# A change to a kernel

A Trainium2 kernel in Tile for eight cores. Each change is traced through the code before it is run; then its result is given, and at the end why.

## The inputs

From the reference program:

~~~python
kernel_name = 'mk_seq_preln_d1_jaxref_r8_724a04'
_drawn_inputs = setup_float32
def setup_float32(seed: int=0):
    np.random.seed(seed)
    _w = jnp.asarray
    def _L0_attn_setup():
        import jax, jax.numpy as jnp
        import numpy as np
        B, S, D, H = (4, 1024, 128, 16)
        HD = D // H
        def elu_feature_map(x):
            return jax.nn.elu(x) + 1.0
        key = jax.random.key(0)
        k1, k2, k3 = jax.random.split(key, 3)
        x = jax.random.normal(k1, (B, S, D), dtype=jnp.float32)
        w_qkv = jax.random.normal(k2, (3 * D, D), dtype=jnp.float32) * D ** (-0.5)
        w_out = jax.random.normal(k3, (D, D), dtype=jnp.float32) * D ** (-0.5)
        return {'x': x, 'w_qkv': w_qkv, 'w_out': w_out}
    _L0_attn_in = _L0_attn_setup()
    def _L0_ffn_setup():
        import jax, jax.numpy as jnp
        import numpy as np
        import math
        B, S, H, I, E = (4, 256, 128, 512, 8)
        TOP_K = 2
        CAPACITY_FACTOR = 1.25
        key = jax.random.key(0)
        k1, k2, k3, k4, k5 = jax.random.split(key, 5)
        x = jax.random.normal(k1, (B, S, H), dtype=jnp.float32)
        W_router = jax.random.normal(k2, (E, H), dtype=jnp.float32) * (1.0 / math.sqrt(H))
        b_router = jnp.zeros((E,), dtype=jnp.float32)
        experts_inter = jax.random.normal(k3, (E, H, I), dtype=jnp.float32) * 0.02
        experts_out = jax.random.normal(k4, (E, I, H), dtype=jnp.float32) * 0.02
        return {'x': x, 'W_router': W_router, 'b_router': b_router, 'experts_inter': experts_inter, 'experts_out': experts_out}
    _L0_ffn_in = _L0_ffn_setup()
    _d = {'L0_attn_x': _L0_attn_in['x'], 'L0_attn_w_qkv': _L0_attn_in['w_qkv'], 'L0_attn_w_out': _L0_attn_in['w_out'], 'L0_ffn_W_router': _L0_ffn_in['W_router'], 'L0_ffn_b_router': _L0_ffn_in['b_router'], 'L0_ffn_experts_inter': _L0_ffn_in['experts_inter'], 'L0_ffn_experts_out': _L0_ffn_in['experts_out']}
    _x0 = _d['L0_attn_x']
    _d['L0_attn_x'] = jax.random.normal(jax.random.fold_in(jax.random.key(0), 1), (8, 1024, 128), dtype=_x0.dtype)
    del _x0
    return _d
def setup_float32(seed=0):
    import zlib
    import numpy as np
    out = dict(_drawn_inputs(seed))
    spreads = {'L0_ffn_b_router': (0.0, 0.8)}
    factors = {'L0_ffn_experts_inter': 2.682}
    for name, (base, spread) in spreads.items():
        noise = np.random.default_rng([zlib.crc32(name.encode()), seed]).standard_normal(out[name].shape)
        drawn = base * np.exp(spread * noise) if base else spread * noise
        out[name] = jnp.asarray(drawn.astype(out[name].dtype))
    for name, factor in factors.items():
        out[name] = (out[name] * factor).astype(out[name].dtype)
    return out
def setup_inputs():
    return {k: jnp.asarray(v).astype(jnp.bfloat16) for k, v in setup_float32(0).items()}
~~~

## The kernel

This version passes the check below.

~~~python
import concourse.bass as bass
import concourse.tile as tile
from concourse import mybir
from concourse.libnrt import PhysicalAddress, get_dma_mask_from_physical, logical_to_physical_core_id
BF = mybir.dt.bfloat16
F32 = mybir.dt.float32
ACTF = mybir.ActivationFunctionType
OP = mybir.AluOpType
AX = mybir.AxisListType
P = 128
NT = 8
D = 128
E = 8
C = 4
CAP = 1280.0
SHARD = ("core_a", "core_b", "hbm")
GROUP = [list(range(8))]
def input_shard_spec():
    return {"L0_attn_x": (SHARD, None, None)}
def rank_phys(arm, rank):
    return logical_to_physical_core_id(arm.logical - arm.logical % 8 + rank)
def kernel(tc, ins, outs):
    nc = tc.nc
    x_in = ins["L0_attn_x"]
    wqkv_in = ins["L0_attn_w_qkv"]
    wout_in = ins["L0_attn_w_out"]
    wr_in = ins["L0_ffn_W_router"]
    br_in = ins["L0_ffn_b_router"]
    w1_in = ins["L0_ffn_experts_inter"]
    w2_in = ins["L0_ffn_experts_out"]
    out = outs[0]
    with (
        tc.tile_pool(name="const", bufs=1) as const,
        tc.tile_pool(name="act", bufs=1) as sb,
        tc.tile_pool(name="hid", bufs=6) as hid,
        tc.tile_pool(name="psum", bufs=1, space=bass.MemoryType.PSUM) as pp,
    ):
        x = sb.tile([P, NT, D], BF, name="x")
        xv = x_in[0].rearrange("(p j) d -> p j d", j=NT)
        nc.sync.dma_start(out=x[:, 0:4, :], in_=xv[:, 0:4, :])
        nc.scalar.dma_start(out=x[:, 4:8, :], in_=xv[:, 4:8, :])
        nc.scalar.preload_act_table_set("natural_log_exp_and_others")
        wq_nat = const.tile([P, 3, D], BF, name="wq_nat")
        nc.sync.dma_start(out=wq_nat[:], in_=wqkv_in.rearrange("(c p) d -> p c d", p=P))
        wo_nat = const.tile([P, D], BF, name="wo_nat")
        nc.sync.dma_start(out=wo_nat[:], in_=wout_in[:, :])
        wr_nat = const.tile([E, D], BF, name="wr_nat")
        nc.sync.dma_start(out=wr_nat[:], in_=wr_in[:, :])
        br = const.tile([P, E], BF, name="br")
        nc.sync.dma_start(out=br[:], in_=br_in[None, :].broadcast_to([P, E]))
        w1 = const.tile([P, E, 512], BF, name="w1")
        w2 = const.tile([P, E, C, D], BF, name="w2")
        for e in range(0, E, 2):
            nc.sync.dma_start(out=w1[:, e:e + 2, :], in_=w1_in[e:e + 2].rearrange("e d i -> d e i"))
            nc.sync.dma_start(out=w2[:, e:e + 2, :, :], in_=w2_in[e:e + 2].rearrange("e (p c) d -> p e c d", c=C))
        ones = const.tile([P, P], BF, name="ones")
        nc.vector.memset(ones[:], 1.0)
        eps = const.tile([P, 1], F32, name="eps")
        nc.vector.memset(eps[:], 1e-5)
        tiny = const.tile([P, 1], F32, name="tiny")
        nc.vector.memset(tiny[:], 1e-30)
        neg1 = const.tile([P, 1], F32, name="neg1")
        nc.vector.memset(neg1[:], -1.0)
        one8 = const.tile([E, 8], F32, name="one8")
        nc.vector.memset(one8[:], 1.0)
        ident = const.tile([P, P], BF, name="ident")
        nc.gpsimd.affine_select(out=ident[:], in_=ones[:], compare_op=OP.is_equal, fill=0.0, base=0,
                                pattern=[[-1, P]], channel_multiplier=1)
        cent = const.tile([P, P], BF, name="cent")
        bm = const.tile([P, 16, 8], BF, name="bm")
        nc.gpsimd.affine_select(out=bm[:], in_=ones[:].rearrange("p (a b) -> p a b", b=8), compare_op=OP.is_ge,
                                fill=0.0, base=0, pattern=[[-8, 16], [0, 8]], channel_multiplier=1)
        nc.gpsimd.affine_select(out=bm[:], in_=bm[:], compare_op=OP.is_ge, fill=0.0, base=7,
                                pattern=[[8, 16], [0, 8]], channel_multiplier=-1)
        bmf = bm[:].rearrange("p a b -> p (a b)")
        tri = const.tile([P, P], BF, name="tri")
        nc.gpsimd.affine_select(out=tri[:], in_=ones[:], compare_op=OP.is_gt, fill=0.0, base=0,
                                pattern=[[1, P]], channel_multiplier=-1)
        tie = const.tile([P, E], F32, name="tie")
        nc.gpsimd.iota(tie[:], pattern=[[-1, E]], base=0, channel_multiplier=0, allow_small_or_imprecise_dtypes=True)
        brt = const.tile([P, E], F32, name="brt")
        before = const.tile([E, 8], F32, name="before")
        nc.gpsimd.affine_select(out=before[:], in_=one8[:], compare_op=OP.is_gt, fill=0.0, base=0,
                                pattern=[[1, 8]], channel_multiplier=-1)
        mybefore = const.tile([E, P], F32, name="mybefore")
        sel9 = sb.tile([P, NT + 1, E], BF, name="sel9")
        nc.gpsimd.memset(sel9[:, 0, :], 0.0)
        pid = nc.vector.partition_id()
        order = tc.manual_schedule(engines={mybir.EngineType.PE, mybir.EngineType.Activation, mybir.EngineType.DVE})
        order.__enter__()
        acc = sb.tile([P, NT, D], F32, name="acc")
        xT2 = sb.tile([P, NT, P], BF, name="xT2")
        wrT = const.tile([P, E], BF, name="wrT")
        def bank(b, shape, dt, name):
            return pp.tile(shape, dt, name=name, offset=2048 * b)
        wT_ps = bank(0, [P, 3 * D + E], BF, "wT_ps")
        tp = [None, None]
        tp[0] = bank(1, [P, 4, P], BF, "tp0")
        k_ps = [bank(2, [P, 4, D], F32, "k0"), bank(3, [P, 4, D], F32, "k1")]
        q_ps = [bank(5, [P, 512], F32, "q0"), bank(6, [P, 512], F32, "q1")]
        xt_ps = [bank(4, [P, 4, P], F32, "xt0"), bank(7, [P, 4, P], F32, "xt1")]
        half = [slice(0, 4), slice(4, 8)]
        for t in (k_ps[0], k_ps[1], q_ps[0], q_ps[1]):
            nc.tensor.matmul(t[:], lhsT=ones[0:1, :], rhs=ones[0:1, None, :].broadcast_to([1, 4, P]), start=True,
                             stop=False)
        xh = sb.tile([P, NT, D], BF, name="xh")
        xT = sb.tile([P, NT, P], BF, name="xT")
        st = sb.tile([P, NT, 6], F32, name="st")
        mv = sb.tile([P, NT, 2], F32, name="mv")
        rs = sb.tile([P, NT], F32, name="rs")
        nb = sb.tile([P, NT], F32, name="nb")
        def rstd(mv, rs, sl):
            nc.scalar.activation(out=rs[:, sl], in_=mv[:, sl, 1], func=ACTF.Ln, bias=eps[:])
            nc.scalar.activation(out=rs[:, sl], in_=rs[:, sl], func=ACTF.Exp, scale=-0.5)
        def apply(h, engines):
            for k, eng in enumerate(engines):
                j = 4 * h + k
                if eng == "a":
                    nc.scalar.activation(out=xh[:, j, :], in_=x[:, j, :], func=ACTF.Identity,
                                         scale=rs[:, j:j + 1], bias=nb[:, j:j + 1])
                elif eng != " ":
                    (nc.vector if eng == "v" else nc.gpsimd).tensor_scalar(
                        out=xh[:, j, :], in0=x[:, j, :], scalar1=mv[:, j, 0:1], scalar2=rs[:, j:j + 1],
                        op0=OP.subtract, op1=OP.mult)
        mh = sb.tile([P, NT], BF, name="mh")
        ml = sb.tile([P, NT], BF, name="ml")
        mhf = sb.tile([P, NT], F32, name="mhf")
        def minus_mean(h):
            sl = half[h]
            nc.gpsimd.tensor_scalar(out=mh[:, sl], in0=mv[:, sl, 0], scalar1=-1.0, scalar2=None, op0=OP.mult)
            nc.gpsimd.tensor_tensor(out=mhf[:, sl], in0=mv[:, sl, 0], in1=mh[:, sl], op=OP.add)
            nc.gpsimd.tensor_scalar(out=ml[:, sl], in0=mhf[:, sl], scalar1=-1.0, scalar2=None, op0=OP.mult)
        def centre(h):
            for m in (mh, ml):
                for j in range(4):
                    nc.tensor.matmul(xt_ps[h][:, j, :], lhsT=m[:, 4 * h + j:4 * h + j + 1].broadcast_to([P, P]),
                                     rhs=ident[:], start=False, stop=False)
        def bn(js):
            for j in js:
                nc.vector.bn_stats(out=st[:, j, :], in_=x[:, j, :])
        def aggr(js):
            for j in js:
                nc.vector.bn_aggr(out=mv[:, j, :], in_=st[:, j, :])
        kf = sb.tile([P, NT, D], BF, name="kf")
        ke = sb.tile([P, NT, D], BF, name="ke")
        qT = sb.tile([P, 2, 512], BF, name="qT")
        qe = sb.tile([P, 2, 512], BF, name="qe")
        wT = const.tile([P, 3, D], BF, name="wT")
        wo = const.tile([P, 2, D], BF, name="wo")
        bn(range(4))
        aggr(range(4))
        rstd(mv, rs, half[0])
        minus_mean(0)
        for h in range(2):
            for j in range(4):
                nc.tensor.matmul(xt_ps[h][:, j, :], lhsT=x[:, 4 * h + j, :], rhs=ident[:],
                                 start=(j == 0), stop=False)
        for c in range(3):
            nc.tensor.transpose(wT_ps[:, c * D:(c + 1) * D], wq_nat[:, c, :], ident[:])
        nc.tensor.transpose(wT_ps[:, 3 * D:], wr_nat[:], ident[0:E, 0:E])
        bn(range(4, 7))
        nc.vector.scalar_tensor_tensor(out=nb[:, half[0]], in0=mv[:, half[0], 0], scalar=-1.0, in1=rs[:, half[0]],
                                       op0=OP.mult, op1=OP.mult)
        apply(0, "vvap")
        nc.scalar.copy(out=wT[:], in_=wT_ps[:, 0:3 * D].rearrange("p (c d) -> p c d", c=3))
        nc.scalar.copy(out=wrT[:], in_=wT_ps[:, 3 * D:])
        centre(0)
        bn([7])
        aggr(range(4, 8))
        rstd(mv, rs, half[1])
        for j in range(4):
            nc.tensor.transpose(tp[0][:, j, :], xh[:, j, :], ident[:])
        nc.vector.tensor_copy(out=xT[:, 0:4, :], in_=tp[0][:])
        apply(1, "vvvp")
        minus_mean(1)
        for j in range(4):
            nc.tensor.matmul(k_ps[0][:, j, :], lhsT=xT[:, j, :], rhs=wT[:, 1, :], start=False, stop=(j == 3))
        nc.tensor.matmul(q_ps[0][:], lhsT=wT[:, 0, :], rhs=xT[:, half[0], :], start=False, stop=True)
        def kexp(h):
            nc.scalar.activation(out=ke[:, half[h], :], in_=k_ps[h][:], func=ACTF.Exp, bias=neg1[:])
        def kfeat(h):
            nc.vector.scalar_tensor_tensor(out=kf[:, half[h], :], in0=ke[:, half[h], :], scalar=1.0,
                                           in1=k_ps[h][:], op0=OP.min, op1=OP.max)
        def qexp(h):
            nc.scalar.activation(out=qe[:, h, :], in_=q_ps[h][:], func=ACTF.Exp, bias=neg1[:])
        def qfeat(h):
            nc.vector.scalar_tensor_tensor(out=qT[:, h, :], in0=qe[:, h, :], scalar=1.0, in1=q_ps[h][:],
                                           op0=OP.min, op1=OP.max)
        kexp(0)
        kfeat(0)
        tp[1] = bank(0, [P, 4, P], BF, "tp1")
        for j in range(4):
            nc.tensor.transpose(tp[1][:, j, :], xh[:, 4 + j, :], ident[:])
        nc.scalar.copy(out=xT[:, 4:8, :], in_=tp[1][:])
        wo_ps = bank(1, [P, 2, D], F32, "wo_ps")
        nc.vector.tensor_scalar(out=cent[:], in0=ident[:], scalar1=1.0 / D, scalar2=None, op0=OP.subtract)
        nc.tensor.matmul(wo_ps[:, 0, :], lhsT=wo_nat[:], rhs=ident[:], start=True, stop=True)
        nc.tensor.matmul(wo_ps[:, 1, :], lhsT=wo_nat[:], rhs=cent[:], start=True, stop=True)
        nc.vector.tensor_copy(out=wo[:], in_=wo_ps[:])
        qexp(0)
        qfeat(0)
        for j in range(4):
            nc.tensor.matmul(k_ps[1][:, j, :], lhsT=xT[:, 4 + j, :], rhs=wT[:, 1, :], start=False, stop=(j == 3))
        nc.tensor.matmul(q_ps[1][:], lhsT=wT[:, 0, :], rhs=xT[:, half[1], :], start=False, stop=True)
        kexp(1)
        kfeat(1)
        qexp(1)
        gt_ps = bank(1, [P, D], F32, "gt_ps")
        ks_ps = bank(2, [P, 2, D], F32, "ks_ps")
        def ksum(js):
            for j in js:
                nc.tensor.matmul(ks_ps[:, 0, :], lhsT=kf[:, j, :], rhs=ones[:], start=(j == 0), stop=(j == NT - 1))
        def kx(js):
            for j in js:
                nc.tensor.matmul(gt_ps[:], lhsT=xh[:, j, :], rhs=kf[:, j, :], start=(j == 0), stop=(j == NT - 1))
        ksum(range(4))
        kx(range(4))
        ksum(range(4, 8))
        kx(range(4, 8))
        kvb = sb.tile([P, D], BF, name="kvb")
        ksb = sb.tile([P, D], BF, name="ksb")
        gt = sb.tile([P, D], BF, name="gt")
        nc.vector.tensor_mul(out=ksb[:], in0=ks_ps[:, 0, :], in1=bmf)
        qfeat(1)
        nc.scalar.copy(out=gt[:], in_=gt_ps[:])
        den_ps = [bank(0, [P, 512], F32, "den0"), bank(1, [P, 512], F32, "den1")]
        nc.tensor.matmul(den_ps[0][:], lhsT=ksb[:], rhs=qT[:, 0, :], start=True, stop=True)
        nc.tensor.matmul(ks_ps[:, 1, :], lhsT=gt[:], rhs=wT[:, 2, :], start=True, stop=True)
        nc.vector.tensor_mul(out=kvb[:], in0=ks_ps[:, 1, :], in1=bmf)
        nc.tensor.matmul(den_ps[1][:], lhsT=ksb[:], rhs=qT[:, 1, :], start=True, stop=True)
        num_ps = [bank(2, [P, 512], F32, "num0"), bank(3, [P, 512], F32, "num1")]
        den = sb.tile([P, 2, 512], F32, name="den")
        aT = sb.tile([P, NT, P], BF, name="aT")
        y_ps = [bank(5, [P, 4, D], F32, "y0"), bank(6, [P, 4, D], F32, "y1")]
        for h in range(2):
            nc.tensor.matmul(num_ps[h][:], lhsT=kvb[:], rhs=qT[:, h, :], start=True, stop=True)
            nc.scalar.activation(out=den[:, h, :], in_=den_ps[h][:], func=ACTF.Ln, bias=tiny[:])
            nc.scalar.activation(out=den[:, h, :], in_=den[:, h, :], func=ACTF.Exp, scale=-1.0)
            nc.vector.scalar_tensor_tensor(out=aT[:, half[h], :].rearrange("p a b -> p (a b)"),
                                           in0=den[:, h, :], scalar=1e6, in1=num_ps[h][:],
                                           op0=OP.min, op1=OP.mult)
        centre(1)
        for h in range(2):
            nc.tensor.matmul(y_ps[h][:], lhsT=ident[:], rhs=x[:, half[h], :], start=True, stop=False)
        sq = sb.tile([P, NT, P], BF, name="sq")
        for h in range(2):
            nc.tensor.matmul(xt_ps[h][:], lhsT=wo[:, 1, :], rhs=aT[:, half[h], :], start=False, stop=True)
            if h == 0:
                nc.scalar.copy(out=xT2[:, half[h], :], in_=xt_ps[h][:])
            else:
                nc.vector.tensor_copy(out=xT2[:, half[h], :], in_=xt_ps[h][:])
            nc.vector.tensor_mul(out=sq[:, half[h], :], in0=xT2[:, half[h], :], in1=xT2[:, half[h], :])
            for j in range(4):
                nc.tensor.matmul(y_ps[h][:, j, :], lhsT=aT[:, 4 * h + j, :], rhs=wo[:, 0, :], start=False,
                                 stop=(j == 3))
        nc.vector.tensor_copy(out=acc[:, half[0], :], in_=y_ps[0][:])
        tiles_of = [(0, 4), (4, 6), (6, 8)]
        y = [sb.tile([P, t1_ - t0_, D], BF, name=f"y{g}") for g, (t0_, t1_) in enumerate(tiles_of)]
        units = [(e, g) for g in range(len(tiles_of)) for e in range(E)]
        hts, ops = {}, {}
        gate = sb.tile([P, NT, E], F32, name="gate")
        nrelu, nop = [0], [0]
        def hp_tile():
            nrelu[0] += 1
            return bank(2 * (nrelu[0] % 2), [P, 1024], F32, f"hp{nrelu[0]}")
        def small(shape, name):
            return bank(4, shape, F32, name)
        def layer1(u, part, dve_every=6):
            e, g = units[u]
            t0_, t1_ = tiles_of[g]
            n = (t1_ - t0_) * P
            if part == 0:
                hts[u] = hid.tile([P, C, n], BF, name=f"ht{u}", tag="ht")
            ht = hts[u]
            if n <= 256:
                if part:
                    return
                c0, step, pitch = 0, 4, n
            else:
                c0, step, pitch = 2 * part, 2, 512
            hp = hp_tile()
            hv = hp[:, 0:step * pitch].rearrange("p (k n) -> p k n", k=step)[:, :, 0:n]
            for k in range(step):
                nc.tensor.matmul(hv[:, k, :], lhsT=w1[:, e, c0 + k:512:C], rhs=xT2[:, t0_:t1_, :],
                                 start=True, stop=True)
            if dve_every is None:
                late.append((ht[:, c0:c0 + step, :], hv))
            elif dve_every and nrelu[0] % dve_every == 0:
                nc.vector.tensor_scalar(out=ht[:, c0:c0 + step, :], in0=hv, scalar1=0.0, scalar2=None, op0=OP.max)
            else:
                nc.scalar.activation(out=ht[:, c0:c0 + step, :], in_=hv, func=ACTF.Relu)
        late = []
        def relu1(u):
            o, i = late.pop(0)
            nc.scalar.activation(out=o, in_=i, func=ACTF.Relu)
        def layer2(u, part):
            e, g = units[u]
            t0_, t1_ = tiles_of[g]
            nt = t1_ - t0_
            if part == 0:
                ops[u] = bank(5 + nop[0] % 3, [P, nt, D], F32, f"op{u}")
                nop[0] += 1
            for j in range(0, nt // 2) if part == 0 else range(nt // 2, nt):
                for c in range(C):
                    nc.tensor.matmul(ops[u][:, j, :], lhsT=hts[u][:, c, j * P:(j + 1) * P], rhs=w2[:, e, c, :],
                                     start=(c == 0), stop=(c == C - 1))
        def combine(u):
            e, g = units[u]
            t0_, t1_ = tiles_of[g]
            for j in range(t1_ - t0_):
                jj = t0_ + j
                dst = y[g][:, j, :] if e == E - 1 else acc[:, jj, :]
                nc.vector.scalar_tensor_tensor(out=dst, in0=ops[u][:, j, :], scalar=gate[:, jj, e:e + 1],
                                               in1=acc[:, jj, :], op0=OP.mult, op1=OP.add)
        def bc(ap):
            return ap.broadcast_to([P, NT, E])
        lg = sb.tile([P, NT, E], F32, name="lg")
        top = sb.tile([P, NT, 8], F32, name="top")
        thr2 = sb.tile([P, NT, 1], F32, name="thr2")
        sel = sel9[:, 1:NT + 1, :]
        nsel = sb.tile([P, E], BF, name="nsel")
        rs2 = sb.tile([P, NT], F32, name="rs2")
        nc.vector.scalar_tensor_tensor(out=brt[:], in0=tie[:], scalar=4e-6, in1=br[:], op0=OP.mult, op1=OP.add)
        nc.vector.tensor_copy(out=mybefore[:], in_=before[:, bass.ds(pid, 1)].broadcast_to([E, P]))
        layer1(0, 0, 0)
        layer1(0, 1, None)
        lg_ps = small([P, NT, E + 1], "lg_ps")
        for j in range(NT):
            nc.tensor.matmul(lg_ps[:, j, 0:E], lhsT=xT2[:, j, :], rhs=wrT[:], start=True, stop=True)
            nc.tensor.matmul(lg_ps[:, j, E:E + 1], lhsT=sq[:, j, :], rhs=ones[:, 0:1], start=True, stop=True)
        nc.scalar.activation(out=rs2[:], in_=lg_ps[:, :, E], func=ACTF.Ln, scale=1.0 / D, bias=eps[:])
        nc.scalar.activation(out=rs2[:], in_=rs2[:], func=ACTF.Exp, scale=-0.5)
        relu1(0)
        rsb = rs2[:, :, None].broadcast_to([P, NT, E])
        nc.vector.tensor_tensor(out=lg[:], in0=lg_ps[:, :, 0:E], in1=rsb, op=OP.mult)
        nc.vector.tensor_tensor(out=lg[:], in0=lg[:], in1=brt[:, None, :].broadcast_to([P, NT, E]), op=OP.add)
        for j in range(NT):
            nc.vector.max(out=top[:, j, :], in_=lg[:, j, :])
        nc.vector.scalar_tensor_tensor(out=thr2[:], in0=top[:, :, 0:1], scalar=-87.3, in1=top[:, :, 1:2],
                                       op0=OP.add, op1=OP.max)
        nc.vector.tensor_tensor(out=sel, in0=lg[:], in1=bc(thr2[:]), op=OP.is_ge)
        with nc.allow_low_precision("counts up to 8 are exact"):
            nc.vector.tensor_reduce(out=nsel[:], in_=sel.rearrange("p j e -> p e j"), axis=AX.X, op=OP.add)
        layer1(1, 0, 0)
        layer2(0, 0)
        cnt_ps = small([P, E], "cnt_ps")
        nc.tensor.matmul(cnt_ps[0:1, :], lhsT=ones[:, 0:1], rhs=nsel[:], start=True, stop=True)
        cnt = sb.tile([1, E], F32, name="cnt")
        nc.vector.tensor_copy(out=cnt[:], in_=cnt_ps[0:1, :])
        nc.vector.tensor_copy(out=acc[:, half[1], :], in_=y_ps[1][:])
        allc = sb.tile([E, E], F32, name="allc")
        with tc.collective(replica_groups=GROUP, shared_outs=[allc[:]], sems=1) as cc:
            (recv,) = cc.sems
            n = cc.remote_dma_broadcast_einops(allc[:], cnt[:], remote_sem=recv, repeat="R p f -> S (R p) f")
            cc.wait_inc(recv, n if isinstance(n, int) else 16, acquire=[allc[:]])
        ex = sb.tile([P, NT, E], F32, name="ex")
        nc.vector.tensor_tensor(out=lg[:], in0=lg[:], in1=bc(top[:, :, 0:1]), op=OP.subtract)
        nc.scalar.activation(out=ex[:], in_=lg[:], func=ACTF.Exp)
        layer1(1, 1, 0)
        layer2(0, 1)
        layer1(2, 0, 0)
        pos_ps = small([P, NT, E], "pos_ps")
        nc.tensor.matmul(pos_ps[:], lhsT=tri[:], rhs=nsel[:, None, :].broadcast_to([P, NT, E]), start=True, stop=False)
        for k in range(NT - 1, 1, -1):
            nc.tensor.matmul(pos_ps[:, k:NT, :], lhsT=ident[:], rhs=sel[:, 0:NT - k, :], start=False, stop=False)
        nc.tensor.matmul(pos_ps[:], lhsT=ident[:], rhs=sel9[:, 0:NT, :], start=False, stop=True)
        ssum = sb.tile([P, NT, 1], F32, name="ssum")
        nc.vector.tensor_reduce(out=ssum[:, :, 0], in_=ex[:], axis=AX.X, op=OP.add)
        nc.vector.reciprocal(out=ssum[:], in_=ssum[:])
        nc.vector.tensor_tensor(out=ssum[:, :, 0], in0=ssum[:, :, 0], in1=rs2[:], op=OP.mult)
        nc.vector.tensor_tensor(out=ex[:], in0=ex[:], in1=sel, op=OP.mult)
        nc.vector.tensor_tensor(out=ex[:], in0=ex[:], in1=bc(ssum[:]), op=OP.mult)
        posx = sb.tile([P, NT, E], F32, name="posx")
        nc.vector.tensor_copy(out=posx[:], in_=pos_ps[:])
        layer2(1, 0)
        layer1(2, 1, 0)
        layer2(1, 1)
        layer1(3, 0, 0)
        base_ps = small([P, E], "base_ps")
        nc.tensor.matmul(base_ps[:], lhsT=mybefore[:], rhs=allc[:], start=True, stop=True)
        nc.vector.tensor_tensor(out=posx[:], in0=posx[:], in1=base_ps[:, None, :].broadcast_to([P, NT, E]), op=OP.add)
        nc.vector.scalar_tensor_tensor(out=gate[:], in0=posx[:], scalar=CAP, in1=ex[:], op0=OP.is_lt, op1=OP.mult)
        layer1(3, 1, 0)
        combine(0)
        combine(1)
        every = [sb.tile([P, 8, (t1_ - t0_) * D], BF, name=f"every{g}") for g, (t0_, t1_) in enumerate(tiles_of)]
        def to_rank0(cc, g):
            t0_, t1_ = tiles_of[g]
            recv = cc.sems[g]
            ov = out.rearrange("r (p j) d -> p r j d", j=NT)[:, :, t0_:t1_, :]
            for arm in tc.SwitchCoreId([mybir.EngineType.Pool, mybir.EngineType.SP], n=128):
                rank = arm.logical % 8
                phys = [rank_phys(arm, r) for r in range(8)]
                masks = [get_dma_mask_from_physical(phys[r], phys[0]) for r in range(8)]
                if rank:
                    to = PhysicalAddress.from_phys(phys[0])
                    cc.remote_dma(every[g][:, rank, :], y[g][:].rearrange("p j d -> p (j d)"), remote_sem=recv,
                                  pid=to.pnc, routing_id=to.rid, dma_engine_mask=masks[rank])
                else:
                    if g == 0:
                        cc.wait_entry_barrier(synchronizes=[t[:] for t in every])
                    cc.wait_inc(recv, sum(bin(m).count("1") for m in masks[1:]), acquire=[every[g][:]])
                    nc.sync.dma_start(out=ov[:, 0], in_=y[g][:])
                    nc.sync.dma_start(out=ov[:, 1:8].rearrange("p r j d -> p r (j d)"), in_=every[g][:, 1:8, :])
        with tc.collective(replica_groups=GROUP, shared_outs=[t[:] for t in every], sems=len(tiles_of)) as cc:
            for u in range(2, len(units)):
                for part in range(2):
                    if u + 2 < len(units):
                        layer1(u + 2, part)
                    layer2(u, part)
                combine(u)
                if u % E == E - 1:
                    to_rank0(cc, u // E)
        order.__exit__(None, None, None)
~~~

## The check

Each version is built for the chip and then run in the instruction-level simulator with its race detector on. The run must end, and the outputs must be finite and agree with the reference within bounds. A version can fail by a data race, a semaphore race, a deadlock, NaN or inf, wrong values, a read of memory that it has not written, or a refusal by the build. The simulator fills memory that was never written with NaN and refuses most reads of bytes that still belong to an earlier tile. Tile gives a tile its slot at its first write; tiles of one tag take their slots in the order in which the code first writes them, while other ready work may be reordered; a deadlock over slots is found when the kernel is built.

## Change 1, to the kernel above

~~~diff
--- before.py
+++ after.py
@@ -57,8 +57,6 @@
         nc.vector.memset(ones[:], 1.0)
         eps = const.tile([P, 1], F32, name="eps")
         nc.vector.memset(eps[:], 1e-5)
-        tiny = const.tile([P, 1], F32, name="tiny")
-        nc.vector.memset(tiny[:], 1e-30)
         neg1 = const.tile([P, 1], F32, name="neg1")
         nc.vector.memset(neg1[:], -1.0)
         one8 = const.tile([E, 8], F32, name="one8")
@@ -67,6 +65,7 @@
         nc.gpsimd.affine_select(out=ident[:], in_=ones[:], compare_op=OP.is_equal, fill=0.0, base=0,
                                 pattern=[[-1, P]], channel_multiplier=1)
         cent = const.tile([P, P], BF, name="cent")
+        nc.vector.tensor_scalar(out=cent[:], in0=ident[:], scalar1=1.0 / D, scalar2=None, op0=OP.subtract)
         bm = const.tile([P, 16, 8], BF, name="bm")
         nc.gpsimd.affine_select(out=bm[:], in_=ones[:].rearrange("p (a b) -> p a b", b=8), compare_op=OP.is_ge,
                                 fill=0.0, base=0, pattern=[[-8, 16], [0, 8]], channel_multiplier=1)
@@ -131,6 +130,7 @@
             nc.gpsimd.tensor_tensor(out=mhf[:, sl], in0=mv[:, sl, 0], in1=mh[:, sl], op=OP.add)
             nc.gpsimd.tensor_scalar(out=ml[:, sl], in0=mhf[:, sl], scalar1=-1.0, scalar2=None, op0=OP.mult)
         def centre(h):
+            minus_mean(h)
             for m in (mh, ml):
                 for j in range(4):
                     nc.tensor.matmul(xt_ps[h][:, j, :], lhsT=m[:, 4 * h + j:4 * h + j + 1].broadcast_to([P, P]),
@@ -150,7 +150,6 @@
         bn(range(4))
         aggr(range(4))
         rstd(mv, rs, half[0])
-        minus_mean(0)
         for h in range(2):
             for j in range(4):
                 nc.tensor.matmul(xt_ps[h][:, j, :], lhsT=x[:, 4 * h + j, :], rhs=ident[:],
@@ -161,18 +160,18 @@
         bn(range(4, 7))
         nc.vector.scalar_tensor_tensor(out=nb[:, half[0]], in0=mv[:, half[0], 0], scalar=-1.0, in1=rs[:, half[0]],
                                        op0=OP.mult, op1=OP.mult)
-        apply(0, "vvap")
+        apply(0, "vvav")
         nc.scalar.copy(out=wT[:], in_=wT_ps[:, 0:3 * D].rearrange("p (c d) -> p c d", c=3))
         nc.scalar.copy(out=wrT[:], in_=wT_ps[:, 3 * D:])
-        centre(0)
         bn([7])
         aggr(range(4, 8))
         rstd(mv, rs, half[1])
         for j in range(4):
             nc.tensor.transpose(tp[0][:, j, :], xh[:, j, :], ident[:])
         nc.vector.tensor_copy(out=xT[:, 0:4, :], in_=tp[0][:])
-        apply(1, "vvvp")
-        minus_mean(1)
+        apply(1, "vvva")
+        nc.vector.scalar_tensor_tensor(out=brt[:], in0=tie[:], scalar=4e-6, in1=br[:], op0=OP.mult, op1=OP.add)
+        nc.vector.tensor_copy(out=mybefore[:], in_=before[:, bass.ds(pid, 1)].broadcast_to([E, P]))
         for j in range(4):
             nc.tensor.matmul(k_ps[0][:, j, :], lhsT=xT[:, j, :], rhs=wT[:, 1, :], start=False, stop=(j == 3))
         nc.tensor.matmul(q_ps[0][:], lhsT=wT[:, 0, :], rhs=xT[:, half[0], :], start=False, stop=True)
@@ -193,12 +192,12 @@
             nc.tensor.transpose(tp[1][:, j, :], xh[:, 4 + j, :], ident[:])
         nc.scalar.copy(out=xT[:, 4:8, :], in_=tp[1][:])
         wo_ps = bank(1, [P, 2, D], F32, "wo_ps")
-        nc.vector.tensor_scalar(out=cent[:], in0=ident[:], scalar1=1.0 / D, scalar2=None, op0=OP.subtract)
         nc.tensor.matmul(wo_ps[:, 0, :], lhsT=wo_nat[:], rhs=ident[:], start=True, stop=True)
         nc.tensor.matmul(wo_ps[:, 1, :], lhsT=wo_nat[:], rhs=cent[:], start=True, stop=True)
         nc.vector.tensor_copy(out=wo[:], in_=wo_ps[:])
         qexp(0)
         qfeat(0)
+        centre(0)
         for j in range(4):
             nc.tensor.matmul(k_ps[1][:, j, :], lhsT=xT[:, 4 + j, :], rhs=wT[:, 1, :], start=False, stop=(j == 3))
         nc.tensor.matmul(q_ps[1][:], lhsT=wT[:, 0, :], rhs=xT[:, half[1], :], start=False, stop=True)
@@ -234,26 +233,26 @@
         y_ps = [bank(5, [P, 4, D], F32, "y0"), bank(6, [P, 4, D], F32, "y1")]
         for h in range(2):
             nc.tensor.matmul(num_ps[h][:], lhsT=kvb[:], rhs=qT[:, h, :], start=True, stop=True)
-            nc.scalar.activation(out=den[:, h, :], in_=den_ps[h][:], func=ACTF.Ln, bias=tiny[:])
+            nc.scalar.activation(out=den[:, h, :], in_=den_ps[h][:], func=ACTF.Ln)
             nc.scalar.activation(out=den[:, h, :], in_=den[:, h, :], func=ACTF.Exp, scale=-1.0)
             nc.vector.scalar_tensor_tensor(out=aT[:, half[h], :].rearrange("p a b -> p (a b)"),
                                            in0=den[:, h, :], scalar=1e6, in1=num_ps[h][:],
                                            op0=OP.min, op1=OP.mult)
         centre(1)
-        for h in range(2):
+        sq = sb.tile([P, NT, P], BF, name="sq")
+        def x1t(h):
+            nc.tensor.matmul(xt_ps[h][:], lhsT=wo[:, 1, :], rhs=aT[:, half[h], :], start=False, stop=True)
+            nc.scalar.copy(out=xT2[:, half[h], :], in_=xt_ps[h][:])
+            nc.vector.tensor_mul(out=sq[:, half[h], :], in0=xT2[:, half[h], :], in1=xT2[:, half[h], :])
+        def x1(h):
             nc.tensor.matmul(y_ps[h][:], lhsT=ident[:], rhs=x[:, half[h], :], start=True, stop=False)
-        sq = sb.tile([P, NT, P], BF, name="sq")
-        for h in range(2):
-            nc.tensor.matmul(xt_ps[h][:], lhsT=wo[:, 1, :], rhs=aT[:, half[h], :], start=False, stop=True)
-            if h == 0:
-                nc.scalar.copy(out=xT2[:, half[h], :], in_=xt_ps[h][:])
-            else:
-                nc.vector.tensor_copy(out=xT2[:, half[h], :], in_=xt_ps[h][:])
-            nc.vector.tensor_mul(out=sq[:, half[h], :], in0=xT2[:, half[h], :], in1=xT2[:, half[h], :])
             for j in range(4):
                 nc.tensor.matmul(y_ps[h][:, j, :], lhsT=aT[:, 4 * h + j, :], rhs=wo[:, 0, :], start=False,
                                  stop=(j == 3))
-        nc.vector.tensor_copy(out=acc[:, half[0], :], in_=y_ps[0][:])
+            nc.vector.tensor_copy(out=acc[:, half[h], :], in_=y_ps[h][:])
+        x1t(0)
+        x1t(1)
+        order.__exit__(None, None, None)
         tiles_of = [(0, 4), (4, 6), (6, 8)]
         y = [sb.tile([P, t1_ - t0_, D], BF, name=f"y{g}") for g, (t0_, t1_) in enumerate(tiles_of)]
         units = [(e, g) for g in range(len(tiles_of)) for e in range(E)]
@@ -283,16 +282,10 @@
             for k in range(step):
                 nc.tensor.matmul(hv[:, k, :], lhsT=w1[:, e, c0 + k:512:C], rhs=xT2[:, t0_:t1_, :],
                                  start=True, stop=True)
-            if dve_every is None:
-                late.append((ht[:, c0:c0 + step, :], hv))
-            elif dve_every and nrelu[0] % dve_every == 0:
+            if dve_every and nrelu[0] % dve_every == 0:
                 nc.vector.tensor_scalar(out=ht[:, c0:c0 + step, :], in0=hv, scalar1=0.0, scalar2=None, op0=OP.max)
             else:
                 nc.scalar.activation(out=ht[:, c0:c0 + step, :], in_=hv, func=ACTF.Relu)
-        late = []
-        def relu1(u):
-            o, i = late.pop(0)
-            nc.scalar.activation(out=o, in_=i, func=ACTF.Relu)
         def layer2(u, part):
             e, g = units[u]
             t0_, t1_ = tiles_of[g]
@@ -320,17 +313,12 @@
         sel = sel9[:, 1:NT + 1, :]
         nsel = sb.tile([P, E], BF, name="nsel")
         rs2 = sb.tile([P, NT], F32, name="rs2")
-        nc.vector.scalar_tensor_tensor(out=brt[:], in0=tie[:], scalar=4e-6, in1=br[:], op0=OP.mult, op1=OP.add)
-        nc.vector.tensor_copy(out=mybefore[:], in_=before[:, bass.ds(pid, 1)].broadcast_to([E, P]))
-        layer1(0, 0, 0)
-        layer1(0, 1, None)
         lg_ps = small([P, NT, E + 1], "lg_ps")
         for j in range(NT):
             nc.tensor.matmul(lg_ps[:, j, 0:E], lhsT=xT2[:, j, :], rhs=wrT[:], start=True, stop=True)
             nc.tensor.matmul(lg_ps[:, j, E:E + 1], lhsT=sq[:, j, :], rhs=ones[:, 0:1], start=True, stop=True)
         nc.scalar.activation(out=rs2[:], in_=lg_ps[:, :, E], func=ACTF.Ln, scale=1.0 / D, bias=eps[:])
         nc.scalar.activation(out=rs2[:], in_=rs2[:], func=ACTF.Exp, scale=-0.5)
-        relu1(0)
         rsb = rs2[:, :, None].broadcast_to([P, NT, E])
         nc.vector.tensor_tensor(out=lg[:], in0=lg_ps[:, :, 0:E], in1=rsb, op=OP.mult)
         nc.vector.tensor_tensor(out=lg[:], in0=lg[:], in1=brt[:, None, :].broadcast_to([P, NT, E]), op=OP.add)
@@ -341,13 +329,10 @@
         nc.vector.tensor_tensor(out=sel, in0=lg[:], in1=bc(thr2[:]), op=OP.is_ge)
         with nc.allow_low_precision("counts up to 8 are exact"):
             nc.vector.tensor_reduce(out=nsel[:], in_=sel.rearrange("p j e -> p e j"), axis=AX.X, op=OP.add)
-        layer1(1, 0, 0)
-        layer2(0, 0)
         cnt_ps = small([P, E], "cnt_ps")
         nc.tensor.matmul(cnt_ps[0:1, :], lhsT=ones[:, 0:1], rhs=nsel[:], start=True, stop=True)
         cnt = sb.tile([1, E], F32, name="cnt")
         nc.vector.tensor_copy(out=cnt[:], in_=cnt_ps[0:1, :])
-        nc.vector.tensor_copy(out=acc[:, half[1], :], in_=y_ps[1][:])
         allc = sb.tile([E, E], F32, name="allc")
         with tc.collective(replica_groups=GROUP, shared_outs=[allc[:]], sems=1) as cc:
             (recv,) = cc.sems
@@ -356,9 +341,6 @@
         ex = sb.tile([P, NT, E], F32, name="ex")
         nc.vector.tensor_tensor(out=lg[:], in0=lg[:], in1=bc(top[:, :, 0:1]), op=OP.subtract)
         nc.scalar.activation(out=ex[:], in_=lg[:], func=ACTF.Exp)
-        layer1(1, 1, 0)
-        layer2(0, 1)
-        layer1(2, 0, 0)
         pos_ps = small([P, NT, E], "pos_ps")
         nc.tensor.matmul(pos_ps[:], lhsT=tri[:], rhs=nsel[:, None, :].broadcast_to([P, NT, E]), start=True, stop=False)
         for k in range(NT - 1, 1, -1):
@@ -372,17 +354,12 @@
         nc.vector.tensor_tensor(out=ex[:], in0=ex[:], in1=bc(ssum[:]), op=OP.mult)
         posx = sb.tile([P, NT, E], F32, name="posx")
         nc.vector.tensor_copy(out=posx[:], in_=pos_ps[:])
-        layer2(1, 0)
-        layer1(2, 1, 0)
-        layer2(1, 1)
-        layer1(3, 0, 0)
         base_ps = small([P, E], "base_ps")
         nc.tensor.matmul(base_ps[:], lhsT=mybefore[:], rhs=allc[:], start=True, stop=True)
         nc.vector.tensor_tensor(out=posx[:], in0=posx[:], in1=base_ps[:, None, :].broadcast_to([P, NT, E]), op=OP.add)
         nc.vector.scalar_tensor_tensor(out=gate[:], in0=posx[:], scalar=CAP, in1=ex[:], op0=OP.is_lt, op1=OP.mult)
-        layer1(3, 1, 0)
-        combine(0)
-        combine(1)
+        for h in range(2):
+            x1(h)
         every = [sb.tile([P, 8, (t1_ - t0_) * D], BF, name=f"every{g}") for g, (t0_, t1_) in enumerate(tiles_of)]
         def to_rank0(cc, g):
             t0_, t1_ = tiles_of[g]
@@ -403,12 +380,13 @@
                     nc.sync.dma_start(out=ov[:, 0], in_=y[g][:])
                     nc.sync.dma_start(out=ov[:, 1:8].rearrange("p r j d -> p r (j d)"), in_=every[g][:, 1:8, :])
         with tc.collective(replica_groups=GROUP, shared_outs=[t[:] for t in every], sems=len(tiles_of)) as cc:
-            for u in range(2, len(units)):
+            for part in range(4):
+                layer1(part // 2, part % 2, 0)
+            for u in range(len(units)):
                 for part in range(2):
                     if u + 2 < len(units):
-                        layer1(u + 2, part)
+                        layer1(u + 2, part, 6 if u > 2 else 0)
                     layer2(u, part)
                 combine(u)
                 if u % E == E - 1:
                     to_rank0(cc, u // E)
-        order.__exit__(None, None, None)
~~~

### Trace

1. Hunks in order.
- `tiny` and its memset are removed.
- `cent` is built on DVE right after `ident`.
- `minus_mean(h)` now runs inside `centre(h)`, and its two separate calls go. This touches `mh`, `ml`, `mhf`.
- `apply(0, "vvap")` becomes `"vvav"`, and `centre(0)` leaves that place. `apply(1, "vvvp")` becomes `"vvva"`. `brt` and `mybefore` are written here.
- `centre(0)` stands after `qfeat(0)`.
- The denominator `Ln` loses `bias=tiny[:]`.
- `x1t` and `x1` are split (banks 4, 7 and 5, 6), and `order.__exit__` moves up to follow `x1t(1)`.
- `late` and `relu1` are removed, and the layer calls interleaved with the router go.
- `x1(0)`, `x1(1)` follow `gate`. Units 0 and 1 are opened inside the second collective, and the loop starts at 0.

2. `tiny`. Does any use remain? The only reader was `bias=tiny[:]`, which is gone. Can `Ln` now see zero? `qT` and `kf` are min(exp(z), 1) max (z+1), where the ones matmul supplies the +1. Both are positive for inputs of this size, and the block-masked `ksb` sums 1024 positive `kf` rows per feature. Every denominator is a sum of positive products, so the logarithm is finite. Other activations, such as the `Exp` with `scale=-0.5`, already pass no bias.

3. `cent`. It reads `ident`, written by the `affine_select` directly above, and is first read by the second `wo_ps` matmul. Writer precedes reader; both operands are SBUF.

4. `centre`. For h=0 its first trip writes `mh[:, 0:4]`, `mhf`, `ml` on GpSimd from `mv[:, 0:4, 0]`, which `aggr(range(4))` wrote. The matmuls then read column `4 * h + j`, columns 0 to 3. For h=1, `aggr(range(4, 8))` wrote `mv`, and columns 4 to 7 are read. All operands are SBUF, legal for GpSimd. Does the later place disturb bank 4 or 7? The `x` matmuls set `start=(j == 0)` there; nothing else writes those banks until `x1t`, whose matmul has `start=False, stop=True`. The Trainium skill states that only a first matmul clears the written bits, so the sum survives.

5. `apply(0, "vvav")`. Positions k=0,1,3 use DVE with `mv[:, j, 0:1]` and `rs[:, j:j + 1]`. Position k=2 is ACT with j=2 and reads `nb[:, 2:3]`. The line above, `out=nb[:, half[0]]`, writes columns 0 to 3. That closes the first half.

6. `apply(1, "vvva")`. Positions k=0,1,2 give j=4,5,6 on DVE, reading `mv` and `rs`, both written for `half[1]` by `aggr(range(4, 8))` and `rstd(mv, rs, half[1])`. Position k=3 gives j = 4*1+3 = 7, on the branch `if eng == "a"`:
`nc.scalar.activation(out=xh[:, j, :], ..., scale=rs[:, j:j + 1], bias=nb[:, j:j + 1])`.
This reads `nb[:, 7:8]`. Who writes that column? `nb` is `sb.tile([P, NT], F32, name="nb")`, shape [128, 8], with no memset. Its one writer is the `scalar_tensor_tensor` with `out=nb[:, half[0]]`, and `half[0]` is `slice(0, 4)`. Before the change, `"vvvp"` sent j=7 to GpSimd, which takes the mean from `mv` and never touches `nb`. The diff adds no write of `nb[:, half[1]]`; its added DVE lines after `apply(1, ...)` write `brt` and `mybefore`. Columns 4 to 7 are therefore never written on any schedule.

7. Consequence. The simulator holds NaN in those bytes. ACT computes func(scale * in + bias), so all 128 elements per partition of `xh[:, 7, :]` would take the NaN bias. From there `tp[1]` transposes it into `xT[:, 7, :]`, and `k_ps[1]` and `q_ps[1]` follow. The unwritten read comes first, on every core.

8. `brt` and `mybefore`. `tie` comes from the iota, `br` from its DMA, `before` from the `affine_select`, `pid` from the register read; all stand earlier. Both first readers are in the router. No gap.

9. `x1` moved behind `gate`. Banks 5 and 6 held `q0` and `q1`, last read by `qfeat`. `y0` must be taken before `op0`, since `combine` needs `acc` copied from `y_ps`. Could `op0` take bank 5 first and block `y0`? The inputs of `x1` (`x`, `ident`, `aT`, `wo`) are ready no later than `xT2`, which `layer1(0, ...)` needs, and `x1` comes earlier in code. `op0` must further wait for `ht0`. No cycle is visible, though how ready work is picked is not fully printed. `x1(h)` writes both halves of `acc`, replacing the removed `half[1]` copy.

10. Early exit of the manual order. Could layer-2 groups of one bank interleave, so that `start=(c == 0)` of j=1 clears the bits under j=0? Pairs of TensorE instructions touching one bank within a tensor keep queue order, so group j=0 finishes c=3 first. `lg_ps` groups are single matmuls. `lg_ps`, `cnt_ps`, `pos_ps` and `base_ps` share bank 4, and none holds it while depending on a later one: `base_ps` needs `allc`, which needs `cnt`, whose copy frees `cnt_ps`.

11. The unit loop. The prelude `layer1(part // 2, part % 2, 0)` runs (0,0), (0,1), (1,0), (1,1). Trip u=0 opens unit 2; u=6 opens unit 8, where n is 256, so part 1 returns early and part 0 covers all four chunks; u=21 opens 23; u=22 and u=23 open nothing. `ht` keeps at most three or so live in code order against six slots. `dve_every` is 0 or 6 everywhere, so no call needs the removed `late`. Each `combine(u)` has its `gate`, and `to_rank0` fires at u=7, 15, 23, with the semaphore counts unchanged.

12. Weighing. The slot-order risk of step 9 is only possible and appears closed by priority. The read of `nb[:, 7:8]` is certain on every schedule and early in the kernel, ahead of anything in the FFN. The NaN it would spread is its consequence, so the forecast names the cause: a read of memory never written, in the ACT `Identity` of tile 7.

Verdict before the run: it reads memory that it has not written, or goes out of bounds (chance of passing: 3 in 100).

### Result

The version read memory that it had not written, or went out of bounds.

~~~text
concourse.bass_interp.WorkerFailure: Worker process crashed during simulation: 1 (exit code 1), 2 (exit code 1), 3 (exit code 1), 4 (exit code 1), 5 (exit code 1), 6 (exit code 1), 7 (exit code 1), 8 (exit code 1)
Worker 1 raised RuntimeError: Attempt to read data for sbuf tensor nb_177 (id: 34) accessed memory that's uninitialized
(The other workers' errors are in this exception's `raised`, and on stderr.)
~~~

## Trying a fix

Step 6 found this fault: the message's uninitialized sbuf tensor nb_177 is `nb`, whose columns 4 to 7 lack a writer when `apply(1, "vvva")` reads `nb[:, 7:8]`. A repair has to write `nb[:, half[1]]` after `rstd(mv, rs, half[1])` and before that call.

~~~diff
--- before.py
+++ after.py
@@ -170,4 +170,6 @@
             nc.tensor.transpose(tp[0][:, j, :], xh[:, j, :], ident[:])
         nc.vector.tensor_copy(out=xT[:, 0:4, :], in_=tp[0][:])
+        nc.vector.scalar_tensor_tensor(out=nb[:, half[1]], in0=mv[:, half[1], 0], scalar=-1.0, in1=rs[:, half[1]],
+                                       op0=OP.mult, op1=OP.mult)
         apply(1, "vvva")
         nc.vector.scalar_tensor_tensor(out=brt[:], in0=tie[:], scalar=4e-6, in1=br[:], op0=OP.mult, op1=OP.add)
~~~

Columns 4 to 7 of `nb` now hold minus mean times `rs`, so the ACT `Identity` of tile 7 has its bias. `mv` and `rs` are complete for `half[1]`, so the DVE line brings no cycle into the manual order and no new space. The remaining risk is a fault the early stop hid: the earlier exit of the manual order, or the moved `x1` with its banks 5 and 6. The walk through both shows none. Chance of passing: 88 in 100.

The patched version passed the check.

The run confirms that the write of `nb[:, half[1]]` closes the fault; it was made in the simulator, not on a chip. The patch cures the fault: column 7 gets a real bias, tile 7 stays on ACT, and nothing of the change is given up. The sentence that a repair has to write `nb[:, half[1]]` was too strict: the call reads only `nb[:, 7:8]`, so a write of that column would do, and keeping tile 7 on a branch that does not read `nb` would need no write at all. The write could also stand directly after `rstd(mv, rs, half[1])`. The pass also covers the early exit and the moved `x1`, though no hunk was run alone.

## Why change 1 failed

The rule, that reading unwritten memory fails, comes from the check's text. Before the change `apply(1, "vvvp")` sent tile 7 to GpSimd, whose branch takes the mean from `mv` and never touches `nb`. A chip would be harmed too (not run): ScalarE computes func(scale * in + bias), so leftover bytes would be added to `xh[:, 7, :]`, which feeds keys, queries and `gt_ps`.

The trace in hindsight. The forecast before the first run was right; steps 6 and 7 decided it and hold.

Step 4 is too narrow in that only a first matmul clears the written bits: the Trainium skill's PSUM page says that a transpose of 2-byte elements clears its bank's bits too. The transposes here go to banks 0 and 1, so the sums in banks 4 and 7 survive as the step concluded.

Step 9 left the doubt "how ready work is picked is not fully printed". Tiles placed by offset that overlap keep their first writes in program order, so `y0` and `y1` are written before `op0` and `op1`. The patched version, with the same early exit and the same place of `x1`, built and ran.

To carry over. When a change moves one element of work to another engine's branch, list the operands that branch reads and find the writer of the exact columns it will index.
